# A change to a kernel

A Trainium2 kernel in raw Bass. Each change is traced through the code before it is run; then its result is given, and at the end why.

## The inputs

The reference program's inputs, by name, type and shape:

~~~text
x: float32 [8, 256, 256]
ctx_1024: float32 [8, 256, 256]
mask_Bx1x1xS2_ik0: int32 [8, 1, 1, 256]
L0_attn_w_qkv: float32 [256, 768]
L0_attn_w_out: float32 [256, 256]
L0_attn_bandha_gate: float32 [16, 8]
L0_xattn_Wq: float32 [256, 256]
L0_xattn_bq: float32 [256]
L0_xattn_Wk: float32 [256, 256]
L0_xattn_bk: float32 [256]
L0_xattn_Wv: float32 [256, 256]
L0_xattn_bv: float32 [256]
L0_xattn_Wo: float32 [256, 256]
L0_xattn_bo: float32 [256]
L0_ffn_Wr: float32 [256, 8]
L0_ffn_W1: float32 [8, 256, 1024]
L0_ffn_W2: float32 [8, 1024, 256]
~~~

## The kernel

This version passes the check below. Parts that the changes do not touch are left out, as marked.

~~~python
from contextlib import ExitStack
import concourse.bass as bass
from concourse import mybir
F32 = mybir.dt.float32
BF16 = mybir.dt.bfloat16
F16 = mybir.dt.float16
I32 = mybir.dt.int32
ALU = mybir.AluOpType
ACT = mybir.ActivationFunctionType
X = mybir.AxisListType.X
PMAX = bass.bass_isa.ReduceOp.max
P = 128
B, S, D = 8, 256, 256
H, HD = 16, 16
KT = D // P
TT = S // P
E, F = 8, 1024
FT = F // P
EPS = 1e-5
CAUSAL_FILL = -1e30
MASKED_SCORE = -1e9
# ... lines 22 to 27 stand in the diff
PAIRS = (BLOCKS - SINGLES) // 2
SPLIT = ALL_PAIRS - PAIRS
NTILE = PAIRS + SINGLES
COLUMNS = ALL_PAIRS + SINGLES
assert 2 * PAIRS + SINGLES == BLOCKS and SINGLES - E <= 2 * SPLIT
ROOM = B * S + TILE
# ... lines 34 to 38 left out
G = P // HD
# ... lines 40 to 71 left out
def wait(eng, sem, value):
    if value <= 0:
        return
    eng.wait_ge(sem, value)
class Steps:
    def __init__(self, eng, sem, per_batch, batch):
        self.eng, self.sem, self.count, self.end = eng, sem, batch * per_batch, per_batch
        self.n = 0
    def link(self, instruction):
        self.n += 1
        assert self.n <= self.end
        instruction.then_inc(self.sem, 1)
        wait(self.eng, self.sem, self.count + self.n)
    def done(self):
        assert self.n == self.end
class Router:
# ... lines 88 to 100 stand in the diff
        self.owner_f = sb("owner_f", [P, COLUMNS], F32)
        self.tile_scale = sb("tile_scale", [P, 2, COLUMNS], F32)
        self.odd = sb("odd", [P, E], F32)
        self.odd_rank = sb("odd_rank", [P, E], F32)
        self.odds = sb("odds", [P, 1], F32)
# ... lines 106 to 116 stand in the diff
        self.below = sb("below", [P, E, E], F32)
        self.rows = sb("rows", [P, B * S // TILE], F32)
        self.tile_no = sb("tile_no", [P, COLUMNS], F32)
        self.tiles = sb("tiles", [P, E], F32)
        self.first = sb("first", [P, E], F32)
        self.behind = sb("behind", [P, E], F32)
        self.rest = sb("rest", [P, E], I32)
        self.owner = sb("owner", [P, COLUMNS], I32)
# ... lines 125 to 133 stand in the diff
            return ctx.enter_context(nc.sbuf_tensor(f"{name}_{n}", shape, dt))
        self.name, self.cross = name, cross
        def sem(n):
            return ctx.enter_context(nc.semaphore(f"{name}_{n}"))
# ... lines 138 to 167 left out
        self.ln_done = sem("ln_done")
# ... lines 169 to 173 left out
        self.wts_in = sem("wts_in")
        self.wq_in = self.wts_in if cross else sem("wq_in")
        self.wk_in = self.wts_in if cross else sem("wk_in")
        self.wq = sb("wq", [P, KT, D], F32)
# ... lines 178 to 184 stand in the diff
        self.qf = sb("qf", [P, KT, S], F32)
        self.kf = sb("kf", [P, KT, S], F32)
        self.qp = sb("qp", [P, 3, KT, S], BF16)
        self.kp = sb("kp", [P, 3, KT, S], BF16)
# ... lines 189 to 191 left out
        self.mx = sb("mx", [P, TT if cross else TT + 1, H], F32)
# ... lines 193 to 198 left out
        self.an = sb("an", [P, TT, D], F32)
        self.aT = self.xT if cross else sb("aT", [P, KT, S], F32)
# ... lines 201 to 233 left out
        R = Router(nc, outer)
# ... lines 235 to 239 left out
def attention(nc, ctx, R, x, ctx_in, mask, w_q1, w_k1, w_v1, w_o1, gate_raw, wqT, bq, wkT, bk, wvT, bv,
              woT, bo, w_r, w_1, w_2):
    def sb(n, shape, dt):
        return ctx.enter_context(nc.sbuf_tensor(n, shape, dt))
    def sem(n):
        return ctx.enter_context(nc.semaphore(n))
    A = Stream(nc, ctx, R, "self", False)
    C = Stream(nc, ctx, R, "cross", True)
# ... lines 248 to 252 left out
    more = sb("more", [P, E, B * S // TILE], F32)
    before = sb("before", [P, E, E], F32)
    passed = sb("passed", [P, ALL_PAIRS, E], F32)
    skipped = sb("skipped", [P, ALL_PAIRS, E], F32)
    owner_f = R.owner_f
# ... lines 258 to 266 stand in the diff
    power = sb("power", [P, E * 2], F32)
    expert_no_i = sb("expert_no_i", [P, E], I32)
    x2, zeros, below = R.x2, R.zeros, R.below
# ... lines 270 to 277 left out
    rank = sb("rank", [P, TT, E], F32)
    chosen = sb("chosen", [P, TT, E], BF16)
    at = sb("at", [P, TT, E], F32)
# ... lines 281 to 287 stand in the diff
    pm = ctx.enter_context(nc.psum_tensor("pm", [P, 2, 512], F32))
    ps = ctx.enter_context(nc.psum_tensor("ps", [P, 2, 512], F32))
    pv = ctx.enter_context(nc.psum_tensor("pv", [P, 2, 512], F32))
    mrow_i = stage[0:B, 0:S].bitcast(I32)
    mrow = stage[0:B, S:2 * S]
    mres = stage[0:B, 2 * S:3 * S]
    mparts = stage[0:B, 3 * S:3 * S + 3 * S // 2].bitcast(BF16).rearrange("b (s t) -> b s t", s=3)
    mparts_d = nc.dram_tensor("mask_parts", (3, B, S), BF16, kind="Internal").ap()
# ... lines 296 to 305 left out
    mask_written = sem("mask_written")
# ... lines 307 to 320 left out
    gate_weights = sem("gate_weights")
    chosen_ready = sem("chosen_ready")
    places_full = sem("places_full")
# ... lines 324 to 329 stand in the diff
    logits_full = sem("logits_full")
    dve_setup = sem("dve_setup")
    block = ctx.enter_context(nc.Block())
    def schedule(iteration):
        for i in range(B + 2):
            iteration(i, i % 2)
    def has(i, shift):
        return 0 <= i + shift < B
    @block.sync
    def _(sp):
        def load_weights(T, wq, wk, wv, wo):
            for dst, src, loaded in ((raw[:, 2 * T.cross], wq, T.wq_in), (raw[:, 2 * T.cross + 1], wk, T.wk_in),
                                     (T.wv[:], wv, T.wts_in), (T.wo[:], wo, T.wts_in)):
                sp.dma_start(dst, src.rearrange("(k p) n -> p k n", p=P)).then_inc(loaded, 16)
        def load_bias(dst, src):
            for half in range(KT):
                with nc.allow_non_contiguous_dma(reason="once, 1 KB"):
                    sp.dma_start(dst[half * (P // KT):(half + 1) * (P // KT)],
                                 src[:, half].rearrange("(p k) -> p k", k=KT)).then_inc(C.wts_in, 16)
        def load_src(T, src, b, full):
            wait(sp, full, b)
            sp.dma_start(T.src, src[b].rearrange("(t p) d -> p t d", p=P)).then_inc(T.src_in, 16)
        def stack(T, b, par, split, parts, of, dst, stacked):
            wait(sp, split, b + 1)
            wait(sp, st_full, T.through(b - 2))
            for place, part in enumerate(of):
                rows = dst[HD * place:HD * (place + 1), par].rearrange("f (g k) t -> f g (k t)", g=G)
                sp.dma_start(rows, parts[:, part].rearrange("p k t -> p (k t)")).then_inc(stacked, 16)
# ... lines 358 to 369 left out
        sp.dma_start(A.src, x[0].rearrange("(t p) d -> p t d", p=P)).then_inc(A.src_in, 16)
# ... lines 371 to 375 left out
        load_bias(C.bq, bq)
        load_bias(C.bk, bk)
        sp.dma_start(C.bv[:], bv.partition_broadcast(P)).then_inc(C.wts_in, 16)
# ... lines 379 to 389 stand in the diff
                wait(sp, st_full, C.through(b - 2))
                if i == 1:
                    sp.wait_ge(const_ready, 2)
                    sp.wait_ge(mask_written, 16)
                rows = mparts_d[:, b, :].unsqueeze(1).to_broadcast((3, H, S))
                sp.dma_start(C.ks[STACK:STACK + MASK_ROWS, 1 - odd], rows).then_inc(mask_stacked, 16)
# ... lines 396 to 398 left out
            if has(i, -1):
                bring_q(C, i - 1, 1 - odd)
            if i == 0:
                sp.wait_ge(dve_setup, 1)
                sp.dma_start(mparts_d.rearrange("s b t -> b s t"), mparts[:]).then_inc(mask_written, 16)
                bring_q(A, 1, 1)
            if has(i, 0):
                stack_max(A, i, odd)
                load_context(i)
            if has(i, 1):
                if i > 0:
                    bring_q(A, i + 1, 1 - odd)
                bring_k(A, i + 1, 1 - odd)
            if has(i, -1):
                stack_max(C, i - 1, 1 - odd)
            if i == B:
                sp.wait_ge(rest_ready, 1)
# ... lines 416 to 422 stand in the diff
        sp.wait_ge(placed, 5)
        expert = sp.value_load(R.owner[0:1, 0:1], min_val=0, max_val=E - 1)
        sp.dma_start(R.raw1[:, 0].rearrange("p (k n) -> p k n", k=KT),
                     w_1[bass.ds(expert, 1)].rearrange("o (k p) n -> p (o k) n", p=P)).then_inc(R.w1_in[0], 16)
        sp.wait_ge(mask_written, 16 * 2)
    @block.gpsimd
    def _(pool):
        setup = Steps(pool, pool_setup, 100, 0)
        setup.link(pool.memset(identf[:], 0.0))
        setup.link(pool.affine_select(out=identf[:], in_=identf[:], compare_op=ALU.not_equal, fill=1.0, base=0,
                                      pattern=[[-1, P]], channel_multiplier=1))
# ... lines 434 to 436 left out
        setup.link(pool.affine_select(out=identb[:], in_=identb[:], compare_op=ALU.not_equal, fill=1.0, base=0,
                                      pattern=[[-1, P]], channel_multiplier=1))
        setup.link(pool.affine_select(out=tri_qk[:], in_=tri_qk[:], compare_op=ALU.is_ge, fill=CAUSAL_FILL,
                                      base=0, pattern=[[-1, P]], channel_multiplier=1))
        setup.link(pool.affine_select(out=tri_kq[:], in_=tri_kq[:], compare_op=ALU.is_ge, fill=CAUSAL_FILL,
                                      base=0, pattern=[[1, P]], channel_multiplier=-1))
        setup.link(pool.memset(zeros[:], 0.0))
        setup.link(pool.memset(R.run[:], 0.0))
        setup.link(pool.memset(below[:], 1.0))
        setup.link(pool.affine_select(out=below[:], in_=below[:], compare_op=ALU.is_gt, fill=0.0, base=0,
                                      pattern=[[1, E], [-1, E]], channel_multiplier=0))
        setup.link(pool.memset(all_ones[:], 1.0))
        setup.link(pool.affine_select(out=upper[:], in_=all_ones[:], compare_op=ALU.is_gt, fill=0.0, base=0,
                                      pattern=[[1, P]], channel_multiplier=-1))
        setup.link(pool.iota(rows_i[:], pattern=[[TILE, B * S // TILE]], base=P, channel_multiplier=0))
# ... lines 452 to 460 stand in the diff
        setup.link(pool.tensor_copy(R.room[:], R.room_i[:]))
        pool.drain().then_inc(const_ready, 1)
        pool.wait_ge(A.src_in, 16)
        pool.tensor_copy(A.res[:], A.src).then_inc(A.res_copied, 1)
# ... lines 465 to 469 left out
        def split_q(T, b):
# ... lines 471 to 474 left out
            c.link(pool.tensor_tensor(T.qf[:], T.qf[:], T.qp[:, 0], ALU.subtract))
            c.link(pool.tensor_copy(T.qp[:, 1], T.qf[:]))
            c.done()
            pool.tensor_tensor(T.qp[:, 2], T.qf[:], T.qp[:, 1], ALU.subtract).then_inc(T.q_split, 1)
        def split_k(T, b):
# ... lines 480 to 483 left out
            c.link(pool.tensor_tensor(T.kf[:], T.kf[:], T.keep.unsqueeze(1).to_broadcast((P, KT, S)), ALU.mult))
            c.link(pool.tensor_copy(T.kp[:, 0], T.kf[:]))
            c.link(pool.tensor_tensor(T.kf[:], T.kf[:], T.kp[:, 0], ALU.subtract))
            c.link(pool.tensor_copy(T.kp[:, 1], T.kf[:]))
            c.done()
            pool.tensor_tensor(T.kp[:, 2], T.kf[:], T.kp[:, 1], ALU.subtract).then_inc(T.k_split, 1)
        pool.wait_ge(C.wts_in, 16 * 11)
        def iteration(i, odd):
            if has(i, -1):
                split_k(C, i - 1)
            if has(i, 0) and i > 0:
# ... lines 495 to 508 stand in the diff
                wait(pool, A.ln_done, i)
                wait(pool, C.res_done, i - 1)
                pool.tensor_tensor(C.res[:], A.out[:], C.bo[:].unsqueeze(1).to_broadcast((P, TT, D)), ALU.add)\
                    .then_inc(C.res_copied, 1)
            if i == B:
# ... lines 514 to 526 stand in the diff
        pe.wait_ge(ident_ready, 1)
        def transpose(T, src, dst_full):
            for k in range(KT):
                for t in range(TT):
                    o = (k * TT + t) * P
                    last = pe.transpose(T.pp[:, o:o + P], src[:, t, k * P:(k + 1) * P], identf[:])
# ... lines 533 to 539 left out
        def values(T, b, before, count):
            wait(pe, before, count)
            for t in range(TT):
                o = T.pp[:, t * D:(t + 1) * D]
# ... lines 544 to 616 left out
        def transpose_weighted(T, b, half, before, count):
            wait(pe, pv_evac, 2 * T.order(b) + half + 1)
            wait(pe, before, count)
# ... lines 620 to 643 left out
        def places(b):
# ... lines 645 to 648 left out
            rows = chosen[:].rearrange("p t e -> p (t e)")
# ... lines 650 to 704 left out
        def iteration(i, odd):
            for s in range(H + LAG):
# ... lines 707 to 722 left out
                if has(i, -1):
# ... lines 724 to 729 left out
                    if s == C_TOKENS_T:
                        wait(pe, A.ln_done, b + 1)
# ... lines 732 to 736 left out
            for s in range(H + LAG):
# ... lines 738 to 756 left out
                if has(i, -2) and s == X2_T:
                    wait(pe, C.ln_done, i - 1)
# ... lines 759 to 766 left out
        pe.wait_ge(max_read, C.through(B - 1))
        fill(pm[:, 0, 0:P], FILL_END)
    @block.scalar
    def _(act):
# ... lines 771 to 776 left out
        def copy(dst, src, full, b, evac):
            wait(act, full, b + 1)
            act.copy(dst, src).then_inc(evac, 1)
# ... lines 780 to 809 left out
        def evac_weighted(T, b, half):
            wait(act, pv_full, T.head(b, 8 * (half + 1)))
            wait(act, T.weights_full, 2 * b - 1 + half)
# ... lines 813 to 831 left out
        for at_place, part in enumerate(K_PARTS):
            rows = A.ks[HD * at_place:HD * (at_place + 1), 0].rearrange("f (g k) t -> f g (k t)", g=G)
            act.dma_start(rows, A.kp[:, part].rearrange("p k t -> p (k t)")).then_inc(A.k_stacked, 16)
# ... lines 835 to 837 left out
        act.activation(C.bq[:], C.bq[:], ACT.Copy, scale=D ** -0.5).then_inc(placed, 1)
# ... lines 839 to 847 left out
        def load_matrix(e, m):
# ... lines 849 to 851 left out
            src = (w_1, w_2)[m][bass.ds(e, 1)]
            dst = stage.rearrange("p (k n) -> p k n", k=(KT, FT)[m])
            act.dma_start(dst, src.rearrange("o (k p) n -> p (o k) n", p=P)).then_inc(stage_in, 16)
# ... lines 855 to 859 left out
        def iteration(i, odd):
            for s in range(H + LAG):
# ... lines 862 to 875 left out
                if has(i, 0) and s == (MOVE if i > 0 else 7):
                    if i == 0:
                        act.wait_ge(dve_setup, 1)
                        act.wait_ge(mask_written, 16)
# ... lines 880 to 911 left out
    def _(dve):
        setup = Steps(dve, dve_chain, 100, 0)
# ... lines 914 to 929 left out
        def split_k(T, b):
# ... lines 931 to 938 left out
            dve.tensor_tensor(T.kp[:, 2], T.kf[:], T.kp[:, 1], ALU.subtract).then_inc(T.k_split, 1)
# ... lines 940 to 947 left out
        def split_max(T, b):
# ... lines 949 to 958 left out
            dve.tensor_tensor(T.np[:, :, 2], T.nr[:], T.np[:, :, 1], ALU.subtract).then_inc(T.nm_split, 1)
        def normalise(T, b, half):
            wait(dve, T.weights_full, 2 * b + half + 1)
# ... lines 962 to 969 left out
        def split_q(T, b):
# ... lines 971 to 973 left out
            dve.tensor_tensor(T.qp[:, 2], T.qf[:], T.qp[:, 1], ALU.subtract).then_inc(T.q_split, 1)
        def split_first(T):
# ... lines 976 to 980 left out
            dve.tensor_tensor(T.qp[:, 2], T.qf[:], T.qp[:, 1], ALU.subtract).then_inc(T.q_split, 1)
# ... lines 982 to 988 left out
        def residual(T, b):
            wait(dve, T.o_full, b + 1)
            wait(dve, T.res_copied, b + 1)
            wait(dve, T.ln_done, b)
# ... lines 993 to 1001 left out
        def layernorm(T, b, readers):
# ... lines 1003 to 1017 left out
            last.then_inc(T.ln_done, 1)
# ... lines 1019 to 1032 left out
        def route(b, step):
# ... lines 1034 to 1042 left out
            if step == 1:
# ... lines 1044 to 1050 left out
                c.link(dve.tensor_tensor(eq[:], other, own, ALU.is_equal))
                c.link(dve.tensor_tensor(eq[:], eq[:], below[:].unsqueeze(1).to_broadcast((P, TT, E, E)), ALU.mult))
            if step == 2:
                c.link(dve.tensor_tensor(gt[:], gt[:], eq[:], ALU.add))
                c.link(dve.tensor_reduce(rank[:], gt[:], X, ALU.add))
                wait(dve, places_full, b)
                dve.tensor_scalar(chosen[:], rank[:], float(TOP), None, ALU.is_lt).then_inc(chosen_ready, 1)
                for k in range(TOP):
                    last = dve.tensor_scalar(R.pick[:, k, bass.ds(b * TT, TT)], rank[:], float(k), None, ALU.is_equal)
                c.link(last)
            if step == 3:
                wait(dve, places_full, b + 1)
                place = rank[:]
                c.link(dve.tensor_tensor(place, C.pp[:, 0:TT * E].rearrange("p (t e) -> p t e", e=E),
                                         R.run[:].unsqueeze(1).to_broadcast((P, TT, E)), ALU.add))
                dve.tensor_tensor(R.run[:], R.run[:], C.pp[:, TT * E:(TT + 1) * E], ALU.add).then_inc(places_read, 1)
                c.link(dve.tensor_tensor(at[:], place, R.room[:].unsqueeze(1).to_broadcast((P, TT, E)), ALU.add))
            if step == 4:
                wait(dve, places_read, b + 1)
                for k in range(TOP):
                    last = dve.tensor_tensor(pw[:, k], R.pick[:, k, bass.ds(b * TT, TT)], at[:], ALU.mult)
# ... lines 1072 to 1078 stand in the diff
            if step == 5:
                for k in range(TOP):
                    last = dve.tensor_tensor(pw[:, k], R.pick[:, k, bass.ds(b * TT, TT)], g[:], ALU.mult)
                c.link(last)
                c.link(dve.tensor_reduce(R.wk[:, :, bass.ds(b * TT, TT)], pw[:], X, ALU.add))
                c.done()
        def measure(e, m, s):
            n = 2 * e + m
            if s == H:
                wait(dve, stage_in, 16 * (n + 1))
                dve.tensor_reduce(largest[:, n:n + 1], stage, X, ALU.max, apply_absolute_value=True)\
                   .then_inc(largest_ready, 1)
        def end(T, b, s, readers):
            if s == WEIGHTED[T.cross]:
                normalise(T, b, 0)
            if s == WEIGHTED[T.cross] + 1:
                normalise(T, b, 1)
            if s == OUT[T.cross]:
                residual(T, b)
            if s == NORM[T.cross]:
# ... lines 1099 to 1158 left out
        dve.wait_ge(places_read, B)
        def over(table, shape):
            return table.to_broadcast(shape)
        setup.link(dve.tensor_tensor(more[:], over(R.run[:].unsqueeze(2), (P, E, B * S // TILE)),
                                 over(R.rows[:].unsqueeze(1), (P, E, B * S // TILE)), ALU.is_gt))
        setup.link(dve.tensor_reduce(R.tiles[:], more[:], X, ALU.add))
        setup.link(dve.tensor_tensor(before[:], over(R.tiles[:].unsqueeze(1), (P, E, E)), R.below[:], ALU.mult))
        setup.link(dve.tensor_reduce(R.first[:], before[:], X, ALU.add))
        setup.link(dve.tensor_tensor(R.behind[:], R.first[:], R.tiles[:], ALU.add))
        paired = slice(0, ALL_PAIRS)
        setup.link(dve.tensor_tensor(passed[:], over(R.behind[:].unsqueeze(1), (P, ALL_PAIRS, E)),
                                 over(R.tile_no[:, paired].unsqueeze(2), (P, ALL_PAIRS, E)), ALU.is_le))
        setup.link(dve.tensor_reduce(owner_f[:, paired], passed[:], X, ALU.add))
        dve.tensor_scalar(R.owner[:, paired], owner_f[:, paired], float(E - 1), None, ALU.min).then_inc(owner_ready, 1)
        setup.link(dve.tensor_tensor(skipped[:], passed[:], over(R.tiles[:].unsqueeze(1), (P, ALL_PAIRS, E)), ALU.mult))
        setup.link(dve.tensor_reduce(start[:], skipped[:], X, ALU.add))
        setup.link(dve.tensor_tensor(start[:], R.tile_no[:, paired], start[:], ALU.subtract))
        setup.link(dve.tensor_scalar(some[:], owner_f[:, paired], float(E), float(TILE), ALU.is_lt, ALU.mult))
        setup.link(dve.tensor_tensor(start[:], start[:], some[:], ALU.mult))
        setup.link(dve.scalar_tensor_tensor(source_f[:], owner_f[:, paired], float(ROOM), start[:], ALU.mult, ALU.add))
        dve.tensor_copy(R.source[:, paired], source_f[:])
        setup.link(dve.tensor_scalar(owner_f[:, paired], owner_f[:, paired], float(E - 1), None, ALU.min))
        setup.link(dve.tensor_tensor(passed[:], over(owner_f[:, paired].unsqueeze(2), (P, ALL_PAIRS, E)),
                                 over(R.expert_no[:].unsqueeze(1), (P, ALL_PAIRS, E)), ALU.is_equal))
        for m in range(2):
            setup.link(dve.tensor_tensor(skipped[:], passed[:],
# ... lines 1185 to 1190 stand in the diff
    def sem(n):
        return ctx.enter_context(nc.semaphore(n))
    XT = TILE // P
    SPREAD = 6
    GROUP = 4
    identf = sb("ident2", [P, P], F32)
    tile_no, first, behind, owner, source, rest = R.tile_no, R.first, R.behind, R.owner, R.source, R.rest
    gs = sb("gs2", [P, NT], F32)
    pw = sb("pw2", [P, TOP, NT, E], F32)
    wk = R.wk
# ... lines 1201 to 1219 stand in the diff
    w1 = sb("w1", [P, 2, 2, KT, F], F16)
    w2 = sb("w2", [P, 3, 2, FT, D], F16)
    unscale = sb("unscale2", [P, E], F32)
    factor = sb("factor", [P, TOP, NT], F32)
    xT = sb("xTt", [P, 2, 2, KT, TILE], F16)
    hid = sb("hid", [P, 2, 2, FT, TILE], F16)
    yt = sb("yt", [P, 2, XT, D], F32)
    yg = sb("yg", [P, NT, TOP, D], F32)
    y = sb("y", [P, NT, D], F32)
    st = sb("fst", [P, NT, 6], F32)
    mv = sb("fmv", [P, NT, 2], F32)
    ve = sb("fve", [P, NT], F32)
    lnv = sb("flnv", [P, NT], F32)
    y0 = sb("fy0", [P, NT], F32)
    yy = sb("fyy", [P, NT], F32)
    rstd = sb("frstd", [P, NT], F32)
    ph = ctx.enter_context(nc.psum_tensor("ph", [P, 4, 512], F32))
    py = ctx.enter_context(nc.psum_tensor("py", [P, 2, 512], F32))
    pt = ctx.enter_context(nc.psum_tensor("pt", [P, 512], F32))
    tables = sem("tables")
# ... lines 1240 to 1247 stand in the diff
    w1_low = sem("w1_low")
    w2_high = sem("w2_high")
    w2_low = sem("w2_low")
# ... lines 1251 to 1259 left out
    gathered = [sem(f"gathered{s}") for s in range(NT // GROUP)]
# ... lines 1261 to 1272 left out
    def column(j):
        if j < 3 * SPREAD:
            return j // 3 * 2 + j % 3 if j % 3 < 2 else ALL_PAIRS + j // 3
        j -= 3 * SPREAD
        return 2 * SPREAD + j if j < PAIRS - 2 * SPREAD else ALL_PAIRS + SPREAD + j - (PAIRS - 2 * SPREAD)
    def blocks(j):
        return XT if column(j) < PAIRS else 1
    def stored_blocks(j):
        return sum(blocks(i) for i in range(j % 2, j + 1, 2))
    @block.sync
    def _(sp):
        def load_w1(j):
            wait(sp, w1_low, j - 1)
            expert = sp.value_load(owner[0:1, bass.ds(column(j), 1)], min_val=0, max_val=E - 1)
            sp.dma_start(raw1[:, j % 2].rearrange("p (k n) -> p k n", k=KT),
                         w_1[bass.ds(expert, 1)].rearrange("o (k p) n -> p (o k) n", p=P))\
              .then_inc(w1_in[j % 2], 16)
        def load_w2(j):
            if j >= 2:
                low_w2_done(sp, j - 2)
            expert = sp.value_load(owner[0:1, bass.ds(column(j), 1)], min_val=0, max_val=E - 1)
            sp.dma_start(raw2[:, j % 2].rearrange("p (k n) -> p k n", k=FT),
                         w_2[bass.ds(expert, 1)].rearrange("o (k p) n -> p (o k) n", p=P))\
# ... lines 1296 to 1330 stand in the diff
            count = sp.value_load(stores[0:1, u:u + 1], min_val=16 * SPREAD, max_val=16 * stored_blocks(NTILE - 2 + u))
            sp.wait_ge(y_stored[u], count)
            sp.sem_inc(R.home_ticks)
        for s in range(NT // GROUP):
            for k in range(TOP):
                rows = R.home_d[k * B * S + s * GROUP * P:k * B * S + (s + 1) * GROUP * P]
                sp.dma_start(yg[:, s * GROUP:(s + 1) * GROUP, k], rows.rearrange("(t p) d -> p t d", p=P))\
                  .then_inc(gathered[s], 16)
        for s in range(NT // GROUP):
# ... lines 1340 to 1342 left out
        for u in range(2):
            sp.wait_ge(y_stored[u], 16 * stored_blocks(NTILE - 2 + u))
        sp.wait_ge(stored, 16 * NT // GROUP)
    @block.gpsimd
    def _(pool):
        c = Steps(pool, tables, 100, 0)
        c.link(pool.memset(identf[:], 0.0))
        c.link(pool.affine_select(out=identf[:], in_=identf[:], compare_op=ALU.not_equal, fill=1.0, base=0,
                                  pattern=[[-1, P]], channel_multiplier=1))
        c.link(pool.memset(weight[:], 16.0))
        pairs = weight[:, 0:3 * SPREAD].rearrange("p (n k) -> p n k", k=3)[:, :, 0:2]
# ... lines 1354 to 1367 stand in the diff
        schedule(step)
    @block.tensor
    def _(pe):
        nothing = R.zeros[:].bitcast(BF16)
# ... lines 1372 to 1374 left out
        def transpose(j, u, i):
            pe.wait_ge(x_in[u], 16 * (i + 1))
            wait(pe, xT_evac, j)
            for k in range(KT):
                for t in range(blocks(j)):
                    o = (k * XT + t) * P
                    last = pe.transpose(pt[:, o:o + P], xin[:, u, t, k * P:(k + 1) * P], identf[:])
            last.then_inc(t_done, 1)
        def hidden(j, u, i):
            n_rows = blocks(j) * P
# ... lines 1385 to 1407 left out
        def step(j, u, i):
# ... lines 1409 to 1416 left out
    def _(act):
        def high_w1(j):
            wait(act, w1_in[j % 2], 16 * (j // 2 + 1))
            wait(act, h_full, 4 * (j - 1))
            act.activation(w1[:, j % 2, 0].rearrange("p k n -> p (k n)"), raw1[:, j % 2], ACT.Identity,
                           scale=scale[:, 0, column(j):column(j) + 1]).then_inc(w1_high, 1)
        def high_w2(j):
            wait(act, w2_in[j % 2], 16 * (j // 2 + 1))
            wait(act, m2_done, j - 2)
            act.activation(w2[:, j % 3, 0].rearrange("p k n -> p (k n)"), raw2[:, j % 2], ACT.Identity,
                           scale=scale[:, 1, column(j):column(j) + 1]).then_inc(w2_high, 1)
        def step(j, u, i):
# ... lines 1429 to 1448 left out
        schedule(step)
# ... lines 1450 to 1454 left out
        for s in range(NT // GROUP):
            sl = slice(s * GROUP, (s + 1) * GROUP)
# ... lines 1457 to 1462 left out
        normalise(NT // GROUP - 1)
    @block.vector
    def _(dve):
        c = Steps(dve, dve_chain, 200, 0)
# ... lines 1467 to 1499 stand in the diff
            for m in range(2):
                c.link(dve.tensor_tensor(matched[:, :, 0:E], match[:, :, 0:E],
                                             over(R.scale[:, :, m].unsqueeze(1), (P, SINGLES, E)), ALU.mult))
                c.link(dve.tensor_reduce(R.tile_scale[:, m, alone], matched[:, :, 0:E], X, ALU.add))
            dve.drain().then_inc(lone_scaled, 1)
        def used_tiles():
            dve.wait_ge(tables_ready, 1)
            c.link(dve.tensor_scalar(lone[:], behind[:, E - 1:E], -float(PAIRS), 0.0, ALU.add, ALU.max))
            c.link(dve.scalar_tensor_tensor(lone[:], lone[:], 2.0, R.odds[:], ALU.mult, ALU.add))
            spread = used[:, 0:3 * SPREAD].rearrange("p (n k) -> p n k", k=3)
            pairs, singles = 2 * SPREAD, 3 * SPREAD + PAIRS - 2 * SPREAD
            c.link(dve.tensor_scalar(spread[:, :, 0:2], tile_no[:, 0:pairs].rearrange("p (n k) -> p n k", k=2),
                                     behind[:, E - 1:E], None, ALU.is_lt))
            c.link(dve.tensor_scalar(spread[:, :, 2], tile_no[:, 0:SPREAD], lone[:, 0:1], None, ALU.is_lt))
            c.link(dve.tensor_scalar(used[:, 3 * SPREAD:singles], tile_no[:, pairs:PAIRS], behind[:, E - 1:E], None,
                                     ALU.is_lt))
            c.link(dve.tensor_scalar(used[:, singles:NTILE], tile_no[:, SPREAD:SINGLES], lone[:, 0:1], None, ALU.is_lt))
            c.link(dve.tensor_tensor(used[:], used[:], tile_no[:, 0:NTILE], ALU.mult))
            c.link(dve.tensor_reduce(ends[:], used[:], X, ALU.max))
            c.link(dve.tensor_scalar(used[:], tile_no[:, 0:NTILE], ends[:, 0:1], None, ALU.is_le))
# ... lines 1520 to 1535 left out
        def evac_x(j, u):
            dve.wait_ge(t_done, j + 1)
            wait(dve, h_full, 4 * (j - 1))
            rows = slice(0, blocks(j) * P)
            tile = pt[:].rearrange("p (k t) -> p k t", k=KT)[:, :, rows]
            dve.tensor_scalar(xT[:, u, 0, :, rows], tile, X_SCALE, None, ALU.mult).then_inc(x_high, 1)
# ... lines 1542 to 1544 left out
        def low_hidden(j, u):
            for f in range(FT // 2):
                dve.wait_ge(relu_done, 4 * j + f + 1)
                rows = slice(0, blocks(j) * P)
                dve.scalar_tensor_tensor(hid[:, u, 1, 2 * f:2 * f + 2, rows],
                                         ph[:, f].rearrange("p (f t) -> p f t", f=2)[:, :, rows],
                                         0.0, hid[:, u, 0, 2 * f:2 * f + 2, rows], ALU.max, ALU.subtract)\
                   .then_inc(low_done, 1)
        def evac_y(j, u, i):
# ... lines 1554 to 1556 left out
            dve.tensor_copy(yt[:, u, 0:blocks(j)], py[:, u].rearrange("p (t d) -> p t d", t=XT)[:, 0:blocks(j)]).then_inc(y_evac, 1)
        def low_w1(j):
            wait(dve, w1_high, j + 2)
            dve.scalar_tensor_tensor(w1[:, j % 2, 1].rearrange("p k n -> p (k n)"), raw1[:, j % 2],
                                     scale[:, 0, column(j):column(j) + 1], w1[:, j % 2, 0].rearrange("p k n -> p (k n)"),
                                     ALU.mult, ALU.subtract).then_inc(w1_low, 1)
        def low_w2(j):
            wait(dve, w2_high, j + 1)
            dve.scalar_tensor_tensor(w2[:, j % 3, 1].rearrange("p k n -> p (k n)"), raw2[:, j % 2],
                                     scale[:, 1, column(j):column(j) + 1], w2[:, j % 3, 0].rearrange("p k n -> p (k n)"),
                                     ALU.mult, ALU.subtract).then_inc(w2_low, 1)
        for k in range(KT):
            dve.wait_ge(w1_high, k + 1)
# ... lines 1570 to 1576 stand in the diff
                evac_x(j + 1, 1 - u)
            if j == 0:
                low_w1(1)
                single_scales()
# ... lines 1581 to 1583 left out
            if j + 2 < NTILE:
# ... lines 1585 to 1587 left out
            if j + 1 < NTILE:
# ... lines 1589 to 1591 left out
        schedule(step)
        evac_y(NTILE - 1, (NTILE - 1) % 2, (NTILE - 1) // 2)
        def finish(s):
            sl = slice(s * GROUP, (s + 1) * GROUP)
# ... lines 1596 to 1602 left out
        for s in range(NT // GROUP):
            sl = slice(s * GROUP, (s + 1) * GROUP)
            dve.wait_ge(gathered[s], 16 * TOP)
# ... lines 1606 to 1654 left out
~~~

## The check

Each version is built for the chip and then run in the instruction-level simulator with its race detector on. The run must end, and the outputs must be finite and agree with the reference within bounds. A version can fail by a data race, a semaphore race, a deadlock, NaN or inf, wrong values, a read of memory that it has not written, or a refusal by the build. The simulator fills memory that was never written with NaN and refuses most reads of bytes that still belong to an earlier tile. The race detector takes semaphore waits and drains, with what follows from them, as order. Queue order serves between TensorE's matmuls and transposes, except in the row-tile case below; on another engine it does not order a compute instruction's write after an earlier compute instruction's read, whatever the distance. It also counts as data races, when nothing orders them, two engines on one PSUM bank and 32-partition quadrant, reads included; two matmuls from different row tiles of one tiling mode into one bank and quadrant; and two Pool instructions in which different Q7 cores both read or both write the same 16 partitions, the cores being counted from each operand's start partition. A wait on an engine's compute instruction covers its earlier compute instructions. Most reads of SBUF or PSUM bytes last written under another tensor's name are refused, padding included.

## Change 1, to the kernel above

~~~diff
--- before.py
+++ after.py
@@ -22,6 +22,7 @@
 TOP = 2
 NT = B * TT
 TILE = 256
+ROW = 272
 BLOCKS = B * S * TOP // P + E - 1
 ALL_PAIRS = BLOCKS // 2
 SINGLES = E + 1
@@ -88,13 +89,16 @@
     def __init__(self, nc, ctx):
         def sb(n, shape, dt):
             return ctx.enter_context(nc.sbuf_tensor(n, shape, dt))
-        self.homes = sb("homes", [P, TOP, NT], I32)
+        self.homes_i = sb("homes_i", [P, TOP, NT], I32)
+        self.homes = sb("homes", [P, TOP, NT], F32)
+        self.nowhere = sb("nowhere", [P, 1], I32)
+        self.single_f = sb("single_f", [P, 2, SINGLES], F32)
         self.slot = sb("slot", [P, TOP, TT], I32)
         self.x2 = sb("x2", [P, NT, D], F32)
         self.pick = sb("pick", [P, TOP, NT, E], F32)
         self.wk = sb("wk", [P, TOP, NT], F32)
         self.run = sb("run", [P, E], F32)
-        self.zeros = sb("zeros", [P, D], F32)
+        self.zeros = sb("zeros", [P, ROW], F32)
         self.unscale = sb("unscale", [P, E, 2], F32)
         self.scale = sb("scale", [P, E, 2], F32)
         self.expert_no = sb("expert_no", [P, E], F32)
@@ -106,11 +110,10 @@
         def sem(n):
             return ctx.enter_context(nc.semaphore(n))
         self.raw1 = sb("raw1", [P, 2, KT * F], F32)
-        self.xin = sb("xin", [P, 2, TILE // P, D], F32)
+        self.xin = sb("xin", [P, 2, TILE // P, ROW], F32)
         self.w1_in = [sem("w1_in0"), sem("w1_in1")]
         self.x_in = [sem("x_in0"), sem("x_in1")]
         self.scattered = sem("scattered")
-        self.named = sem("named")
         self.slot_ready = sem("slot_ready")
         self.home_ticks = sem("home_ticks")
         self.source_f = sb("source_f", [P, ALL_PAIRS], F32)
@@ -125,9 +128,8 @@
         self.source = sb("source", [P, COLUMNS], I32)
         self.room_i = sb("room_i", [P, E], I32)
         self.room = sb("room", [P, E], F32)
-        self.home_d = nc.dram_tensor("home_y", (TOP * B * S + E * ROOM + TILE, D), F32, kind="Internal").ap()
-        self.name_d = nc.dram_tensor("home_of_row", (E * ROOM + TILE, 1), I32, kind="Internal").ap()
-        self.xs_d = nc.dram_tensor("sorted_x", (E * ROOM + TILE, D), F32, kind="Internal").ap()
+        self.home_d = nc.dram_tensor("home_y", (TOP * B * S + NTILE * TILE, D), F32, kind="Internal").ap()
+        self.xs_d = nc.dram_tensor("sorted_x", (E * ROOM + TILE, ROW), F32, kind="Internal").ap()
 class Stream:
     def __init__(self, nc, ctx, R, name, cross):
         def sb(n, shape, dt):
@@ -178,7 +180,7 @@
         self.wk = sb("wk", [P, KT, D], F32)
         self.wv = sb("wv", [P, KT, D], F32)
         self.wo = sb("wo", [P, KT, D], F32)
-        self.src = R.xin[:, cross]
+        self.src = R.xin[:, cross, :, 0:D]
         self.xT = sb("xT", [P, KT, S], F32)
         self.cT = sb("cT", [P, KT, S], F32) if cross else self.xT
         self.res = sb("res", [P, TT, D], F32)
@@ -258,9 +260,13 @@
     start = sb("start", [P, ALL_PAIRS], F32)
     some = sb("some", [P, ALL_PAIRS], F32)
     source_f = R.source_f
+    key_owner = sb("key_owner", [P, 2 * E], F32)
+    key_source = sb("key_source", [P, 2 * E], F32)
+    key = sb("key", [P, 2 * E], F32)
     rows_i = sb("rows_i", [P, B * S // TILE], I32)
     tile_no_i = sb("tile_no_i", [P, COLUMNS], I32)
     stage = R.raw1[:, 0]
+    named = R.raw1[:, 1, 0:TOP * TT * ROW].rearrange("p (k t d) -> p k t d", k=TOP, t=TT)
     raw = R.raw1[:, 1].rearrange("p (m k n) -> p m k n", m=4, k=KT)
     largest = sb("largest", [P, E * 2], F32)
     largest_all = sb("largest_all", [P, E * 2], F32)
@@ -281,7 +287,6 @@
     pw = sb("pw", [P, TOP, TT, E], F32)
     slot_f = sb("slot_f", [P, TOP, TT], F32)
     slot = R.slot
-    unnamed = sb("unnamed", [P, (E * ROOM + TILE) // P], I32)
     wr = sb("wr", [P, KT, E], F32)
     x2T = sb("x2T", [P, KT, S], F32)
     p = sb("p", [P, 2 * FOUR, 2 * S], F32)
@@ -324,6 +329,7 @@
     places_read = sem("places_read")
     rest_ready = sem("rest_ready")
     cleared = sem("cleared")
+    carried = sem("carried")
     owner_ready = sem("owner_ready")
     slot_ready = R.slot_ready
     scattered = R.scattered
@@ -379,11 +385,9 @@
         sp.dma_start(C.bo[:], bo.partition_broadcast(P)).then_inc(C.wts_in, 16)
         bring_q(A, 0, 0)
         def iteration(i, odd):
-            if i == 1:
-                sp.dma_start(R.name_d.rearrange("(p n) o -> p (n o)", p=P), unnamed[:]).then_inc(cleared, 16)
             if i == B:
                 sp.dma_start(R.xs_d[E * ROOM:E * ROOM + TILE].rearrange("(n p) d -> p n d", p=P),
-                             zeros[:].unsqueeze(1).to_broadcast((P, TILE // P, D))).then_inc(mask_written, 16)
+                             zeros[:].unsqueeze(1).to_broadcast((P, TILE // P, ROW))).then_inc(mask_written, 16)
             if has(i, -1):
                 b = i - 1
                 bring_k(C, b, 1 - odd)
@@ -416,7 +420,7 @@
                 for e in range(E):
                     row = sp.value_load(R.rest[0:1, e:e + 1], min_val=0, max_val=E * ROOM - P - S)
                     sp.dma_start(R.xs_d[bass.ds(row, P + S)].rearrange("(n p) d -> p n d", p=P),
-                                 R.zeros[:].unsqueeze(1).to_broadcast((P, (P + S) // P, D))).then_inc(cleared, 16)
+                                 R.zeros[:].unsqueeze(1).to_broadcast((P, (P + S) // P, ROW))).then_inc(cleared, 16)
         schedule(iteration)
         sp.wait_ge(owner_ready, 1)
         sp.wait_ge(largest_ready, 2 * E)
@@ -452,9 +456,10 @@
         setup.link(pool.tensor_copy(R.rows[:], rows_i[:]))
         setup.link(pool.iota(tile_no_i[:], pattern=[[1, COLUMNS]], base=0, channel_multiplier=0))
         setup.link(pool.tensor_copy(R.tile_no[:], tile_no_i[:]))
-        setup.link(pool.iota(R.homes[:], pattern=[[B * S, TOP], [P, NT]], base=0, channel_multiplier=1))
-        setup.link(pool.iota(unnamed[:], pattern=[[1, (E * ROOM + TILE) // P]], base=TOP * B * S,
-                             channel_multiplier=(E * ROOM + TILE) // P))
+        setup.link(pool.iota(R.homes_i[:], pattern=[[B * S, TOP], [P, NT]], base=0, channel_multiplier=1))
+        setup.link(pool.tensor_copy(R.homes[:], R.homes_i[:]))
+        setup.link(pool.iota(R.nowhere[:], pattern=[[1, 1]], base=TOP * B * S, channel_multiplier=1))
+        setup.link(pool.tensor_copy(zeros[:, D:D + 1], R.nowhere[:]))
         setup.link(pool.iota(expert_no_i[:], pattern=[[1, E]], base=0, channel_multiplier=0))
         setup.link(pool.tensor_copy(R.expert_no[:], expert_no_i[:]))
         setup.link(pool.iota(R.room_i[:], pattern=[[ROOM, E]], base=0, channel_multiplier=0))
@@ -495,14 +500,6 @@
                 wait(pool, A.src_in, 16 * (i + 1))
                 wait(pool, A.res_done, i)
                 pool.tensor_copy(A.res[:], A.src).then_inc(A.res_copied, 1)
-            if has(i, -3):
-                if i == 3:
-                    pool.wait_ge(cleared, 16)
-                for k in range(TOP):
-                    for t in range(TT):
-                        pool.indirect_dma_start(R.name_d, bass.IndirectOffsetOnAxis(ap=slot[:, k, t:t + 1], axis=0),
-                                                R.homes[:, k, (i - 3) * TT + t:(i - 3) * TT + t + 1], None)\
-                            .then_inc(R.named, 16)
             if has(i, 1):
                 split_q(A, i + 1)
             if has(i, -1):
@@ -514,13 +511,22 @@
                 pool.wait_ge(largest_ready, 2 * E)
                 pool.partition_all_reduce(largest_all[:], largest[:], P, PMAX).then_inc(largest_all_ready, 1)
             if has(i, -2):
+                tokens = slice((i - 2) * TT, (i - 1) * TT)
+                wait(pool, C.ln_done, i - 1)
+                wait(pool, scattered, 16 * TOP * TT * (i - 2))
+                pool.tensor_copy(named[:, :, :, D], R.homes[:, :, tokens])
+                for k in range(TOP):
+                    last = pool.tensor_copy(named[:, k, :, 0:D], x2[:, tokens])
+                last.then_inc(carried, 1)
                 wait(pool, slot_ready, i - 1)
+                wait(pool, carried, i - 1)
                 if i - 2 == B - 1:
-                    pool.wait_ge(cleared, 16 * (E + 1))
+                    pool.wait_ge(cleared, 16 * E)
                 for k in range(TOP):
                     for t in range(TT):
-                        pool.indirect_dma_start(R.xs_d, bass.IndirectOffsetOnAxis(ap=slot[:, k, t:t + 1], axis=0),
-                                                x2[:, (i - 2) * TT + t], None).then_inc(scattered, 16)
+                        pool.indirect_dma_start(R.xs_d,
+                                                bass.IndirectOffsetOnAxis(ap=slot[:, k, t:t + 1], axis=0),
+                                                named[:, k, t], None).then_inc(scattered, 16)
         schedule(iteration)
     @block.tensor
     def _(pe):
@@ -1072,7 +1078,6 @@
                 c.link(last)
                 c.link(dve.tensor_reduce(slot_f[:], pw[:], X, ALU.add))
                 wait(dve, scattered, 16 * TOP * TT * b)
-                wait(dve, R.named, 16 * TOP * TT * b)
                 dve.tensor_copy(slot[:], slot_f[:]).then_inc(slot_ready, 1)
             if step == 4 and b == B - 2:
                 dve.tensor_tensor(R.rest[:], R.run[:], R.room[:], ALU.add).then_inc(rest_ready, 1)
@@ -1185,6 +1190,34 @@
                                      over(R.scale[:, :, m].unsqueeze(1), (P, ALL_PAIRS, E)), ALU.mult))
             setup.link(dve.tensor_reduce(R.tile_scale[:, m, paired], skipped[:], X, ALU.add))
         route(B - 1, 5)
+        match, matched = (t[:].rearrange("p n e -> p (n e)")[:, 0:SINGLES * 2 * E].rearrange("p (n e) -> p n e", n=SINGLES)
+                          for t in (passed, skipped))
+        setup.link(dve.scalar_tensor_tensor(more[:], over(R.rows[:].unsqueeze(1), (P, E, B * S // TILE)), -float(P),
+                                            over(R.run[:].unsqueeze(2), (P, E, B * S // TILE)), ALU.add, ALU.is_lt))
+        setup.link(dve.tensor_reduce(R.odd[:], more[:], X, ALU.add))
+        setup.link(dve.tensor_tensor(R.odd[:], R.odd[:], R.tiles[:], ALU.subtract))
+        dve.tensor_reduce(R.odds[:], R.odd[:], X, ALU.add)
+        setup.link(dve.tensor_tensor(before[:], over(R.odd[:].unsqueeze(1), (P, E, E)), R.below[:], ALU.mult))
+        dve.tensor_reduce(R.odd_rank[:], before[:], X, ALU.add)
+        setup.link(dve.tensor_scalar(key[:, 0:E], R.odd[:], -1.0, float(COLUMNS), ALU.add, ALU.mult))
+        dve.tensor_tensor(key[:, 0:E], key[:, 0:E], R.odd_rank[:], ALU.add)
+        dve.tensor_scalar(key[:, E:2 * E], R.tile_no[:, 0:E], R.odds[:, 0:1], None, ALU.add)
+        dve.tensor_copy(key_owner[:, 0:E], R.expert_no[:])
+        last_pairs = slice(PAIRS, ALL_PAIRS)
+        for half in range(2):
+            split = bass.ds(E + half, SPLIT, step=2)
+            dve.tensor_copy(key_owner[:, split], R.owner_f[:, last_pairs])
+            dve.tensor_scalar(key_source[:, split], R.source_f[:, last_pairs], float(half * P - E * ROOM), None, ALU.add)
+        setup.link(dve.scalar_tensor_tensor(key_source[:, 0:E], R.tiles[:], float(TILE), R.room[:], ALU.mult, ALU.add))
+        setup.link(dve.tensor_scalar(key_source[:, 0:E], key_source[:, 0:E], -float(E * ROOM), None, ALU.add))
+        setup.link(dve.tensor_tensor(match, over(key[:].unsqueeze(1), (P, SINGLES, 2 * E)),
+                                 over(R.tile_no[:, 0:SINGLES].unsqueeze(2), (P, SINGLES, 2 * E)), ALU.is_equal))
+        for n, table in enumerate((key_owner, key_source)):
+            setup.link(dve.tensor_tensor(matched, match, over(table[:].unsqueeze(1), (P, SINGLES, 2 * E)),
+                                         ALU.mult))
+            setup.link(dve.tensor_reduce(R.single_f[:, n], matched, X, ALU.add))
+        dve.tensor_copy(R.owner[:, slice(ALL_PAIRS, COLUMNS)], R.single_f[:, 0])
+        dve.tensor_scalar(R.source[:, slice(ALL_PAIRS, COLUMNS)], R.single_f[:, 1], float(E * ROOM), None, ALU.add)
 def experts(nc, ctx, R, w_1, w_2, out):
     def sb(n, shape, dt):
         return ctx.enter_context(nc.sbuf_tensor(n, shape, dt))
@@ -1201,19 +1234,17 @@
     used = sb("used", [P, NTILE], F32)
     lone = sb("lone", [P, 1], F32)
     ends = sb("ends", [P, 1], F32)
-    more = sb("more2", [P, E, B * S // TILE], F32)
-    before = sb("before2", [P, E, E], F32)
-    key = sb("key", [P, 2 * E], F32)
-    key_source = sb("key_source", [P, 2 * E], F32)
-    key_owner = sb("key_owner", [P, 2 * E], F32)
     match = sb("match", [P, SINGLES, 2 * E], F32)
     matched = sb("matched", [P, SINGLES, 2 * E], F32)
-    single_f = sb("single_f", [P, 2, SINGLES], F32)
+    single_f = R.single_f
     stores_f = sb("stores_f", [P, 2], F32)
     stores = sb("stores", [P, 2], I32)
     nmr = sb("nmr", [P, NT], F32)
     weight = sb("weight", [P, NTILE], F32)
     home = sb("home", [P, NTILE, XT], I32)
+    apart_i = sb("apart_i", [P, NTILE, XT], I32)
+    apart = sb("apart", [P, NTILE, XT], F32)
+    away = sb("away", [P, XT], F32)
     raw1, xin, scale = R.raw1, R.xin, R.tile_scale
     w1_in, x_in = R.w1_in, R.x_in
     raw2 = sb("raw2", [P, 2, FT * D], F32)
@@ -1240,8 +1271,7 @@
     tables_ready = sem("tables_ready")
     dve_chain = sem("dve_chain2")
     stores_ready = sem("stores_ready")
-    home_in = [sem("home_in0"), sem("home_in1")]
-    lone_ready = sem("lone_ready")
+    home_read = sem("home_read")
     lone_scaled = sem("lone_scaled")
     w2_in = [sem("w2_in0"), sem("w2_in1")]
     w1_high = sem("w1_high")
@@ -1296,35 +1326,23 @@
               .then_inc(w2_in[j % 2], 16)
         def load_x(j, u):
             wait(sp, t_done, j - 1)
+            wait(sp, home_read, j - 1)
             row = sp.value_load(source[0:1, bass.ds(column(j), 1)], min_val=0, max_val=E * ROOM + (XT - blocks(j)) * P)
-            sp.dma_start(xin[:, u, 0:blocks(j)], R.xs_d[bass.ds(row, blocks(j) * P)].rearrange("(t p) d -> p t d", p=P))\
+            sp.dma_start(xin[:, u, 0:blocks(j)],
+                         R.xs_d[bass.ds(row, blocks(j) * P)].rearrange("(t p) d -> p t d", p=P))\
               .then_inc(x_in[u], 16)
-        def load_home(j, u):
-            wait(sp, home_in[u], 16 * (j // 2))
-            row = sp.value_load(source[0:1, bass.ds(column(j), 1)], min_val=0, max_val=E * ROOM + (XT - blocks(j)) * P)
-            with nc.allow_non_contiguous_dma(reason="1 KB"):
-                sp.dma_start(home[:, j, 0:blocks(j)],
-                             R.name_d[bass.ds(row, blocks(j) * P)].rearrange("(t p) o -> p (t o)", p=P))\
-                  .then_inc(home_in[u], 16)
         sp.wait_ge(R.scattered, 16 * TOP * TT * B)
         load_x(0, 0)
         load_x(1, 1)
         load_w1(1)
         load_w2(0)
         def step(j, u, i):
-            if j == 0:
-                sp.wait_ge(lone_ready, 1)
             if j + 2 < NTILE:
                 load_w1(j + 2)
             if j + 1 < NTILE:
                 load_w2(j + 1)
             if j + 2 < NTILE:
                 load_x(j + 2, u)
-            if j == 1:
-                sp.wait_ge(R.named, 16 * TOP * TT * B)
-                load_home(0, 0)
-            if j > 0:
-                load_home(j, u)
         schedule(step)
         sp.wait_ge(stores_ready, 1)
         for u in range(2):
@@ -1354,14 +1372,21 @@
         c.link(pool.memset(pairs, 16.0 * XT))
         c.link(pool.memset(weight[:, 3 * SPREAD:3 * SPREAD + PAIRS - 2 * SPREAD], 16.0 * XT))
         pool.drain().then_inc(tables_ready, 1)
-        for k in range(TOP):
-            for t in range(TT):
-                pool.indirect_dma_start(R.name_d, bass.IndirectOffsetOnAxis(ap=R.slot[:, k, t:t + 1], axis=0),
-                                        R.homes[:, k, (B - 1) * TT + t:(B - 1) * TT + t + 1], None)\
-                    .then_inc(R.named, 16)
+        c.link(pool.iota(apart_i[:], pattern=[[TILE, NTILE], [P, XT]], base=0, channel_multiplier=0))
+        c.link(pool.tensor_copy(apart[:], apart_i[:]))
+        def take_homes(j):
+            pool.wait_ge(x_in[j % 2], 16 * (j // 2 + 1))
+            name, mine = xin[:, j % 2, 0:blocks(j), D], apart[:, j, 0:blocks(j)]
+            c.link(pool.tensor_scalar(away[:, 0:blocks(j)], name, float(TOP * B * S), None, ALU.is_ge))
+            c.link(pool.tensor_tensor(away[:, 0:blocks(j)], away[:, 0:blocks(j)], mine, ALU.mult))
+            pool.tensor_tensor(home[:, j, 0:blocks(j)], name, away[:, 0:blocks(j)], ALU.add).then_inc(home_read, 1)
+        for j in range(2):
+            take_homes(j)
         def step(j, u, i):
+            if j + 2 < NTILE:
+                take_homes(j + 2)
             pool.wait_ge(y_evac, j + 1)
-            pool.wait_ge(home_in[u], 16 * (j // 2 + 1))
+            pool.wait_ge(home_read, j + 1)
             for t in range(blocks(j)):
                 pool.indirect_dma_start(R.home_d, bass.IndirectOffsetOnAxis(ap=home[:, j, t:t + 1], axis=0),
                                         yt[:, u, t], None).then_inc(y_stored[u], 16)
@@ -1467,33 +1492,6 @@
         def over(table, shape):
             return table.to_broadcast(shape)
         alone = slice(ALL_PAIRS, COLUMNS)
-        def single_tiles():
-            c.link(dve.scalar_tensor_tensor(more[:], over(R.rows[:].unsqueeze(1), (P, E, B * S // TILE)), -float(P),
-                                                over(R.run[:].unsqueeze(2), (P, E, B * S // TILE)), ALU.add, ALU.is_lt))
-            c.link(dve.tensor_reduce(R.odd[:], more[:], X, ALU.add))
-            c.link(dve.tensor_tensor(R.odd[:], R.odd[:], R.tiles[:], ALU.subtract))
-            dve.tensor_reduce(R.odds[:], R.odd[:], X, ALU.add)
-            c.link(dve.tensor_tensor(before[:], over(R.odd[:].unsqueeze(1), (P, E, E)), R.below[:], ALU.mult))
-            dve.tensor_reduce(R.odd_rank[:], before[:], X, ALU.add)
-            c.link(dve.tensor_scalar(key[:, 0:E], R.odd[:], -1.0, float(COLUMNS), ALU.add, ALU.mult))
-            dve.tensor_tensor(key[:, 0:E], key[:, 0:E], R.odd_rank[:], ALU.add)
-            dve.tensor_scalar(key[:, E:2 * E], R.tile_no[:, 0:E], R.odds[:, 0:1], None, ALU.add)
-            dve.tensor_copy(key_owner[:, 0:E], R.expert_no[:])
-            last_pairs = slice(PAIRS, ALL_PAIRS)
-            for half in range(2):
-                split = bass.ds(E + half, SPLIT, step=2)
-                dve.tensor_copy(key_owner[:, split], R.owner_f[:, last_pairs])
-                dve.tensor_scalar(key_source[:, split], R.source_f[:, last_pairs], float(half * P - E * ROOM), None, ALU.add)
-            c.link(dve.scalar_tensor_tensor(key_source[:, 0:E], R.tiles[:], float(TILE), R.room[:], ALU.mult, ALU.add))
-            c.link(dve.tensor_scalar(key_source[:, 0:E], key_source[:, 0:E], -float(E * ROOM), None, ALU.add))
-            c.link(dve.tensor_tensor(match[:], over(key[:].unsqueeze(1), (P, SINGLES, 2 * E)),
-                                     over(R.tile_no[:, 0:SINGLES].unsqueeze(2), (P, SINGLES, 2 * E)), ALU.is_equal))
-            for n, table in enumerate((key_owner, key_source)):
-                c.link(dve.tensor_tensor(matched[:], match[:], over(table[:].unsqueeze(1), (P, SINGLES, 2 * E)),
-                                             ALU.mult))
-                c.link(dve.tensor_reduce(single_f[:, n], matched[:], X, ALU.add))
-            dve.tensor_copy(R.owner[:, alone], single_f[:, 0])
-            dve.tensor_scalar(R.source[:, alone], single_f[:, 1], float(E * ROOM), None, ALU.add).then_inc(lone_ready, 1)
         def single_scales():
             c.link(dve.tensor_tensor(match[:, :, 0:E], over(single_f[:, 0].unsqueeze(2), (P, SINGLES, E)),
                                          over(R.expert_no[:].unsqueeze(1), (P, SINGLES, E)), ALU.is_equal))
@@ -1570,7 +1568,6 @@
             last = dve.scalar_tensor_tensor(w1[:, 0, 1, k], raw1[:, 0, k * F:(k + 1) * F], scale[:, 0, 0:1],
                                             w1[:, 0, 0, k], ALU.mult, ALU.subtract)
         last.then_inc(w1_low, 1)
-        single_tiles()
         evac_x(0, 0)
         def step(j, u, i):
             if not (j == NTILE - 1):
~~~

### Trace

1. The diff in order.
   - ROW=272 is added. `homes` becomes F32 beside `homes_i`; `nowhere` and `single_f` join R; `zeros` becomes [P,272].
   - `xin` rows become 272 wide, with `src` cut to 0:D. Semaphore `named` and `name_d` go. `xs_d` is 272 wide and `home_d` shrinks to 4096+NTILE*256 rows.
   - `key*` tables move to attention. `named` is a view of `raw1[:, 1]`. `unnamed` goes and semaphore `carried` is added.
   - SP: the name clear goes and the zero stores widen. Pool setup: new iotas and copies.
   - Pool iteration: the name scatter goes; copies into `named` and a wait on `carried` come, and `cleared` is awaited at 16*E.
   - DVE: the `R.named` wait goes, and the single-tile tables are computed at the end of attention.
   - Experts: `apart`, `away` and `home_read` come; `home_in`, `lone_ready` and `load_home` go. Pool gains `take_homes`.

2. Numbers: BLOCKS = 32+7 = 39, ALL_PAIRS 19, SINGLES 9, PAIRS 15, SPLIT 4, NTILE 24, COLUMNS 28. The pool `Steps` in experts allows 100 links: 5 + 2 + 2*24 = 55, so its assertion holds.

3. Is `named` written memory in every column it sends? It covers 2*2*272 = 1088 of the 2048 elements of `raw1[:, 1]`. Columns 257 to 271 are not written by the copies, but `load_weights` filled all four matrices of `raw` there, under the same tensor name. The values are finite, and the printed transposes take only columns below D.

4. Can the first pool write to `named` meet a late reader of `raw`? It comes at i=2 after `wait(pool, C.ln_done, i - 1)`, value 1. The layer norm of batch 0 in the cross stream follows from projections with every placed weight of both streams, so the reads of `raw` are behind it.

5. Reuse of `named`: at i=3, `wait(pool, scattered, 16 * TOP * TT * (i - 2))` asks 64, which is the four DMAs of i=2 at 16 each. At i=9 it asks 448. The Trainium skill's DMA page says only the full increment means that all data landed, and these waits ask for full multiples of whole batches. `wait(pool, carried, i - 1)` puts the copies before the scatter. The old code had `slot_ready` at this place, which already lay behind `C.ln_done` and the previous scatter, so no new cycle arises.

6. `cleared` now gets 8*16 = 128 and is awaited at `16 * E` = 128 before the last batch. The pad tile at E*ROOM comes with `mask_written`, awaited at 32. Its column D is 4096+p from `pool.tensor_copy(zeros[:, D:D + 1], R.nowhere[:])`, linked before the `const_ready` drain.

7. Are pad names unique? In a 128-row block, cleared rows carry distinct values of 4096 + offset mod 128. `apart` adds 256*j + 128*t. The largest is at most 4096+127+23*256+128, below 4096+24*256. Real names are below 4096 and get 0 from `is_ge`. No index repeats within one scatter and none is out of bounds.

8. The moved DVE tables: `match` and `matched` need 9*16 = 144 elements of the 152 in `passed` and `skipped`; their earlier readers are linked. `odd_rank` is unlinked, but the next linked instruction's wait covers it. Nothing overwrites `R.odd` after the `odds` read. `single_f` and the last `R.owner`, `R.source` writes fall before the end of attention's block. The removed `lone_ready` guarded the same columns inside experts. Experts' SP already reads paired `source` with no in-block wait on DVE, which in the passing version can rest only on the block boundary; the moved writes sit on that same boundary.

9. `xin` reuse: `load_x(j + 2)` waits `home_read` j+1 and `t_done` j+1, so both readers of tile j are finished. Can pool block for ever in `take_homes(j + 2)`? It needs x_in of tile j+2, which needs `home_read` j+1 (taken at the start or in step j-2), tile j's transposes and w1 low part, and the w2 low part of j-1. Pool has issued the y scatters through j-1, and none of those conditions needs scatter j. No cycle shows.

10. `raw1[:, 1]` in experts is overwritten by `load_w1(1)` after `sp.wait_ge(R.scattered, 16 * TOP * TT * B)`, 512, so every scatter has finished reading `named`.

11. The scratch `away` is a single buffer [P,2] for all tiles. Question: what orders its next write after the last read? In `take_homes(0)`, the first two operations go through `c.link`, with waits. The third, `pool.tensor_tensor(home[:, j, 0:blocks(j)], name, away[:, 0:blocks(j)], ALU.add).then_inc(home_read, 1)`, reads `away[:, 0:2]` and is not followed by a wait on pool.

12. `take_homes(1)` follows directly. Its first line waits `x_in[1]` >= 16. That increment comes from `load_x(1, 1)`, whose `wait(sp, home_read, j - 1)` has value 0 and returns without waiting. Next comes `c.link(pool.tensor_scalar(away[:, 0:blocks(j)], ...))`, a write to the same bytes; column(0)=0 and column(1)=1 are both pairs, so both use two columns. `c.link` waits after that write, not before. Nothing orders the write behind the read of `take_homes(0)`.

13. Could a later trip be covered? Step 0 calls `take_homes(2)`: x_in[0] >= 32 comes from `load_x(2)`, which waits `home_read` >= 1, and so covers tile 0 only. The read made for tile 1 has count 2. For step j, x_in gives `home_read` j+1 and the previous step's `pool.wait_ge(home_read, j + 1)` gave j; the last read is count j+2. The order is one short on every trip.

14. Does queue order on pool help? The check counts queue order between TensorE's matmuls and transposes, except in the row-tile case; on another engine it does not order a compute instruction's write after an earlier compute instruction's read. The Trainium skill's GPSIMD page likewise says completion does not hold back the next Pool instruction. All operands start at partition 0, so each core meets its own lanes, but the check still wants a wait. No drain stands between.

15. Weighing: the attention part closes on its waits. The `away` reuse is unordered on every schedule, first between `take_homes(0)` and `take_homes(1)`. Values would probably come out right, yet the race detector should report a write after a read on `away`. The forecast is a data race.

Verdict before the run: it fails with a data race (chance of passing: 7 in 100).

### Result

The version was refused by the build.

~~~text
AssertionError: tensor_tensor on nc.gpsimd: an integer add needs in0, in1 and out of one dtype, got dt.float32, dt.float32 and dt.int32 (neuron-cc: NCC_EBIR028 "Integer TensorTensor operation add requires matching dtypes for all operands"); convert first, or use nc.vector.tensor_tensor
  line 241, in decoder_layer: experts(nc, ctx, R, w_1, w_2, out)
  line 1364, in experts: @block.gpsimd
  line 1384, in _: take_homes(j)
  line 1382, in take_homes: pool.tensor_tensor(home[:, j, 0:blocks(j)], name, away[:, 0:blocks(j)], ALU.add).then_inc(home_read, 1)
~~~

## Trying a fix

The message refuses the last operation of `take_homes`: an add on `nc.gpsimd` whose `name` (a column of `xin`) and `away` are float32, while `home` is int32. The order of its dtypes is in0, in1, out. The old code loaded integer names by DMA; the change carries them as F32 and makes this add convert as well. No trace step checked that. A repair can add in float32 and convert by a separate copy. Names and sums stay below 4096 + 24*256 = 10240, exact in float32, so `away` can take the sum. The other printed Pool `tensor_tensor` calls show no such mixed add; the one for `R.rest` runs on DVE. Steps 11 to 13 also found a fault that this refusal hides: the last read of `away` is not awaited before the next tile's first write. A wait for `home_read` at j supplies that order, as count j is the final read for tile j-1.

~~~diff
--- before.py
+++ after.py
@@ -1376,9 +1376,11 @@
         c.link(pool.tensor_copy(apart[:], apart_i[:]))
         def take_homes(j):
+            wait(pool, home_read, j)
             pool.wait_ge(x_in[j % 2], 16 * (j // 2 + 1))
             name, mine = xin[:, j % 2, 0:blocks(j), D], apart[:, j, 0:blocks(j)]
             c.link(pool.tensor_scalar(away[:, 0:blocks(j)], name, float(TOP * B * S), None, ALU.is_ge))
             c.link(pool.tensor_tensor(away[:, 0:blocks(j)], away[:, 0:blocks(j)], mine, ALU.mult))
-            pool.tensor_tensor(home[:, j, 0:blocks(j)], name, away[:, 0:blocks(j)], ALU.add).then_inc(home_read, 1)
+            c.link(pool.tensor_tensor(away[:, 0:blocks(j)], name, away[:, 0:blocks(j)], ALU.add))
+            pool.tensor_copy(home[:, j, 0:blocks(j)], away[:, 0:blocks(j)]).then_inc(home_read, 1)
         for j in range(2):
             take_homes(j)
~~~

The add now has one dtype, and the copy converts exact whole numbers. `home_read` rises after the linked read of `xin`, so `load_x` stays safe. The new wait at j asks only for copies already issued, so it cannot block, and it orders the reuse of `away`. Links grow to 5 + 2 + 3*24 = 79, below 100. The main risk is a fault in the engine blocks not yet built, such as a left-out use of the wider `R.zeros`. Chance of passing: 72 in 100.

The patched version passed the check.

The pass confirms that the add in F32 with a separate copy builds, and that the whole version agrees with the reference; it was not run on a chip. The patch cures the fault and keeps the change, at the price of one more Pool instruction per tile. `wait(pool, home_read, j)` gives up any overlap of a tile's `away` write with the last operation of the tile before. It was not run alone, so its need is not proven.

## Why change 1 failed

The rule comes from the message: an integer `tensor_tensor` add on Pool needs both inputs and the output of one dtype, and the build took this add, with two float32 inputs and an int32 output, as an integer add. The GPSIMD page of the Trainium skill is consistent with it, since its exact integer add has all three of one 32-bit integer dtype. Before the change no Pool add made `home`: `load_home` brought I32 names from `name_d` into it by DMA, with no conversion.

On a chip. The build refuses this version, so no program exists and nothing reaches a chip.

The trace in hindsight. Step 11 quoted the refused instruction and asked only about the order of `away`. No step compared the dtypes of its operands, though the diff prints `home` as I32 and `xin` and `away` as F32. That a Pool add may convert on output was assumed unchecked. The passing code converts on Pool with a copy of its own, `pool.tensor_copy(R.room[:], R.room_i[:])`, or adds on DVE, as in `dve.tensor_tensor(R.rest[:], R.run[:], R.room[:], ALU.add)`.

Steps 11 to 14 found what the check's rules count as a second fault, which no run shows: the unordered reuse of `away`. The patched version closes it with `wait(pool, home_read, j)`. Step 15 forecast a data race as the result, and that was false: the build refused the version before any race could be reported.

To carry over. When a change adds a Pool `tensor_tensor` add, compare the declared dtypes of both inputs and the output before tracing its order: F32 inputs with an I32 output are refused. Put the conversion in a `tensor_copy` of its own, or do the add on DVE, as the message also allows.
